# Vision transformer layer with patch embedding, attention and mixture of experts

A Trainium2 kernel in raw Bass, and a series of changes to it. Each change is traced through the code, then its result is given.

The kernel embeds 32 images as 64 patches of 128 channels, adds a class token per image, and applies attention with relative position terms followed by eight routed experts. The engines run separate instruction streams that are written out in full, and counting semaphores such as `o_ok`, `x2T_ps` and `gelu_ok` order them. All matmul results pass through eight PSUM banks that are reused from phase to phase: `REL_BANKS` and `OP_BANKS` for attention, `bank[7]` for the transposed second normalisation, and `h_bank` for expert hidden units. In the expert phase TensorE interleaves `turn2`, `router` and `up`, ScalarE interleaves `norm2`, `evac_x2` and `gelu`, and VectorE computes the low parts of the split activations in `low`. Small filler matmuls from `keep_warm` keep TensorE busy between dependent steps.

## The inputs

The reference program's inputs, by name, type and shape:

~~~text
x: float32 [32, 1, 128, 128]
cls_tok: float32 [1, 1, 128]
L0_tok_W1_w: float32 [128, 256]
L0_tok_W1_b: float32 [128]
L0_tok_W1_sw: float32 [128, 256]
L0_tok_W1_sb: float32 [128]
L0_tok_W2_w: float32 [128, 256]
L0_tok_W2_b: float32 [128]
L0_tok_W2_sw: float32 [128, 256]
L0_tok_W2_sb: float32 [128]
L0_tok_W3_w: float32 [128, 128]
L0_tok_W3_b: float32 [128]
L0_tok_eps_in1: float32 [256]
L0_tok_eps_out1: float32 [128]
L0_tok_eps_in2: float32 [256]
L0_tok_eps_out2: float32 [128]
L0_attn_Wq: float32 [128, 128]
L0_attn_bq: float32 [128]
L0_attn_Wk: float32 [128, 128]
L0_attn_bk: float32 [128]
L0_attn_Wv: float32 [128, 128]
L0_attn_bv: float32 [128]
L0_attn_Wo: float32 [128, 128]
L0_attn_bo: float32 [128]
L0_attn_rel_k: float32 [137, 16]
L0_attn_rel_v: float32 [137, 16]
L0_ffn_Wr: float32 [8, 128]
L0_ffn_br: float32 [8]
L0_ffn_W1: float32 [8, 128, 256]
L0_ffn_b1: float32 [8, 256]
L0_ffn_W2: float32 [8, 256, 128]
L0_ffn_b2: float32 [8, 128]
~~~

## The kernel

This version passes the check below. Parts that the changes do not touch are left out, as marked.

~~~python
from contextlib import ExitStack
import numpy as np
import concourse.bass as bass
from concourse import mybir
ALU = mybir.AluOpType
ACT = mybir.ActivationFunctionType
AX_X = mybir.AxisListType.X
F32 = mybir.dt.float32
F32R = mybir.dt.float32r
P = 128
IMG = 32
NPATCH = 64
PAIRS = IMG // 2
TOK = IMG * NPATCH
C = 128
PIX = 256
H, HD = 8, 16
PJ = H // 2
HALF = P // 2
QC = NPATCH + 1
E = 8
FH = 256
BLK = 512
NBLK = TOK // BLK
TPB = BLK // P
MAX_REL = 68
SCALE = 1.0 / float(np.sqrt(C))
EPS = 1e-5
ALL = TOK + IMG
NT = PAIRS + 1
FB = ALL // 5
K_ID, K_PE, K_E8, K_VM, K_E8T = 0, 128, 256, 384, 512
K_PM, K_HP, K_KP, K_PR, K_PRIO = 640, 644, 646, 648, 664
K_ALL = 672
V_B1, V_SB1, V_EO1, V_B2, V_SB2, V_EO2, V_BQ, V_BK, V_BV, V_FB1 = 0, 1, 2, 3, 4, 5, 6, 7, 8, 9
NVEC = V_FB1 + E * FH // P
M_W3, M_WR, M_RK, M_RV, M_XC = 0, 128, 136, 265, 330
M_ALL = 331
IN_BANKS = (6, 7, 0, 1)
Y_BANKS = (3, 5, 4, 5)
OP_BANKS = (1, 2, 3, 5)
REL_BANKS = (4, 5, 6, 0)
CLS = 128 + M_ALL
def constants():
    p = np.arange(P)[:, None]
    c = np.arange(P)[None, :]
    k = np.zeros((P, K_ALL), np.float32)
    k[:, K_ID:K_ID + P] = p == c
    pos = np.arange(NPATCH, dtype=np.float32)[:, None]
    div = np.exp(np.arange(0, C, 2, dtype=np.float32) * np.float32(-np.log(10000.0) / C))
    ang = pos * div
    pe = np.stack([np.sin(ang), np.cos(ang)], axis=-1).reshape(NPATCH, C)
    k[:, K_PE:K_PE + C] = np.concatenate([pe, pe], axis=0)
    k[:, K_E8:K_E8 + P] = p // HD == c % H
    k[:, K_VM:K_VM + P] = p % 2 == (c // HD) % 2
    k[:, K_E8T:K_E8T + P] = p % H == c // HD
    k[:, K_PM:K_PM + 2] = (p // 32) % 2 == np.arange(2)
    k[:, K_HP:K_HP + 2] = (p // HD) % 2 == np.arange(2)
    k[:, K_KP:K_KP + 2] = p // NPATCH == np.arange(2)
# ... lines 60 to 62 left out
def vit_kernel(nc, consts, x, cls_tok, W1_w, W1_b, W1_sw, W1_sb, W2_w, W2_b, W2_sw, W2_sb, W3_w, W3_b,
               eps_in1, eps_out1, eps_in2, eps_out2, Wq, bq, Wk, bk, Wv, bv, Wo, bo, rel_k, rel_v,
               Wr, br, fW1, fb1, fW2, fb2, out):
    with ExitStack() as ctx:
        def sb(name, cols, parts=P):
            return ctx.enter_context(nc.sbuf_tensor(name, [parts, cols], F32))
        def sem(name):
            return ctx.enter_context(nc.semaphore(name))
        banks = ctx.enter_context(nc.psum_tensor("banks", [P, 8 * 512], F32))
# ... lines 72 to 75 left out
        PT = region_c[:, :].rearrange("p (j b q) -> p j b q", j=PJ, b=IMG)
        gate = region_c[:, 2 * TOK:3 * TOK]
        region_d = sb("region_d", 2 * 2 * ALL)
        QP = region_d[:, 0:2 * TOK].rearrange("p (j b q) -> p j b q", j=2, b=IMG)
        QPf = region_d[:, 0:2 * TOK].rearrange("p (j t) -> p j t", j=2)
        HB = region_d[:, :].rearrange("p (u s t) -> p u s t", u=2, s=2)
# ... lines 82 to 88 left out
        QT = sb("QT", ALL)
        xn2T = QT
        KT = sb("KT", NT * P)
        acc = KT[:, :].rearrange("p (t c) -> p t c", t=NT)
        h0 = sb("h0", TOK)
        h0v = h0[:, :].rearrange("p (t c) -> p t c", c=C)
# ... lines 95 to 97 left out
        SP = [region_e[:, 520 * i:520 * i + 520] for i in range(4)]
        xnT = sb("xnT", TOK)
        OT = xnT
# ... lines 101 to 103 left out
        VBD = vbd[:, :].rearrange("p (b c) -> p b c", b=IMG)
        RVBD = sb("RVBD", QC * 32)
        RV = RVBD[:, :].rearrange("p (q s d) -> p q s d", q=QC, s=2)
        stb = sb("stb", 1024)
        ST = [stb[:, 0:512], stb[:, 512:1024]]
# ... lines 109 to 116 left out
        RKB = relk_bd[:, :].rearrange("p (r s) -> p r s", s=2)
# ... lines 118 to 135 left out
        nb = sb("nb", 4)
        stats = sb("stats", NT * 6)
        mv = sb("mv", NT * 2)
        ve = sb("ve", NT)
        rstd = sb("rstd", NT)
        nmr = sb("nmr", NT)
        mhalf = sb("mhalf", 4)
        clsv = sb("clsv", 8)
# ... lines 144 to 150 left out
        ptt = sb("ptt", NPATCH)
        top = sb("top", 2 * H)
        ntop = sb("ntop", 2 * H)
        esum = sb("esum", 2 * H)
        rsum = sb("rsum", 2 * H)
        nSc = sb("nSc", PAIRS * H)
        PcA = sb("PcA", PAIRS * H)
        lg = sb("lg", NT * E)
        rt = sb("rt", 4 * NT * E)
        rs_ = sb("rs_", 2 * NT)
        combT = vbd[:, 0:5 * P]
        combP = vbd[:, 5 * P:10 * P]
        comb = combP.rearrange("p (t e) -> p t e", e=32)
        early = ExitStack()
        region_a = early.enter_context(nc.sbuf_tensor("region_a", [P, 8192], F32))
        xraw = region_a[:, 0:4096].rearrange("p (s n) -> p s n", s=2)
        xperm = region_a[:, 4096:8192]
        A2 = region_a[:, :].rearrange("p (j b q) -> p j b q", j=PJ, b=IMG)
        region_b = early.enter_context(nc.sbuf_tensor("region_b", [P, 4096], F32))
        xT = region_b[:, :].rearrange("p (r t) -> p r t", r=2)
        KM = region_b[:, :].rearrange("p (t s) -> p t s", s=2)
        early.close()
        w1_sb = sb("w1_sb", E * FH)
        w2_all = sb("w2_all", E * 2 * C)
        w2_sb = w2_all[:, :].rearrange("p (e s d) -> p e s d", e=E, s=2)
        w1_hi, w1_lo, x_hi, x_lo = (ctx.enter_context(nc.sbuf_tensor(n, [P, w], F32R)) for n, w in (
            ("w1_hi", E * FH), ("w1_lo", E * FH), ("x_hi", ALL), ("x_lo", ALL)))
        names = """d_const d_rows d_bias d_w1 d_w2 d_x0 d_x1 d_x2 d_small d_rel d_rvd d_attn d_ffn d_fw1 d_out w1hi_ok w1_split
        xlo_ok xloD_ok xhi_ok vec_ps vecs_ok eo_act ei_act wn_ok wnT_ps wnT_okA wnT_ok cls_n misc_ps misc_ok nb_ok d_w0
        d_cls d_w3 xperm_ok xT_ps xT_evA xT_evD g_ps gate_ok  in_ps xi_ok y_ps h0_ok ve_ok
        rstd_ok xn_ok xnT_ps xnT_ok vz_ok q_ps k_ps v_ps QT_ok KT_ok QP_ok KM_ok VBD_ok cls_ps clsv_ok a2_ps
        a2_evA a2_evD kcq_ok tc_ok q0z_ok q0_ok tcT_ps tc_red c0_ps cx_ok cexp_ok p0d_ok p0T_ps ptc_ok pc_m ve_c
        rstd_c s1_ps st_ok s_ps top_ok dc_ok e_ok r_ok half_ok pn_ok pc_ok pt_ps pt_ok w1_ps w1_ev rep_ok pcT_ps pcx_ok
        w2_ps o_ok oc_ok op_ps opc_ps h1_ok h1a_ok h1c_ok ve2_ok rstd2_ok xn2_ok x2T_ps x2T_ok  lg_ps
        lg_ok lexp_ok comb_ok cT_ps cT_ok base_ps acc_ok h_ps gelu_ok y2_ps cz_ok lz_ok cb_ok h0o_ok d_h0s d_h0q nm_ok nmr_ok relkb_ok dve_c dve_m act_c
        pool_c""".split()
        S = {n: sem(n) for n in names}
        def chain(eng, name):
            n = [0]
            def link(ins):
                n[0] += 1
                ins.then_inc(S[name], 1)
                eng.wait_ge(S[name], n[0])
            return link
        UNITS = [(e, blk, s) for blk in range(5) for e in range(2) for s in range(2)]
        UNITS += [(e, blk, s) for e in range(2, E) for blk in range(5) for s in range(2)]
        unit = {u: i for i, u in enumerate(UNITS)}
        def h_bank(i):
            return i % 4 if i < 12 else 5 + i - 12 if i < 14 else (i - 2) % 4
        def h_before(i):
            return i - 3 if i < 12 else 0 if i < 14 else i - 5 if i < 18 else i - 3
        def out_expert(e, g):
            return 5 + 5 * e + g
        def out_bank(u):
            return 4 + u % 4
        def a2_bank(i, g):
            return (2 if i % 2 == 0 else 0) + g
# ... lines 208 to 211 left out
        def _(sp_):
# ... lines 213 to 216 left out
            for r, b in ((V_EO1, eps_out1), (V_EO2, eps_out2), (V_B1, W1_b), (V_SB1, W1_sb), (V_B2, W2_b),
                         (V_SB2, W2_sb)):
                sp_.dma_start(rows[r:r + 1, :], b.unsqueeze(0)).then_inc(S["d_rows"], 16)
            for i, w in enumerate((W2_w, W2_sw)):
                sp_.dma_start(wprep[:, 2 + i, :], w).then_inc(S["d_w2"], 16)
            sp_.dma_start(xraw[:, 1, :], xv[1]).then_inc(S["d_x2"], 16)
            for i, w in enumerate((Wq, Wk, Wv, Wo)):
                sp_.dma_start(wqkvo[:, i * C:(i + 1) * C], w).then_inc(S["d_attn"], 16)
            for par in range(2):
                src = bass.AP(tensor=rel_v.tensor, offset=rel_v.offset + 5 * HD, ap=[[HD, NPATCH], [1, QC * HD]])
                sp_.dma_start(region_d[NPATCH * par:NPATCH * par + NPATCH, 3072:3072 + QC * HD], src).then_inc(S["d_rvd"], 16)
            ov = out.rearrange("(r b) t c -> b t r c", b=2)
            oq = out[:, 1:QC, :].rearrange("b (t f) c -> f b t c", f=4)
# ... lines 230 to 238 left out
            sp_.dma_start(w1_sb[:, :].rearrange("p (e h) -> p e h", e=E), fW1.rearrange("e d h -> d e h"))\
                .then_inc(S["d_fw1"], 16)
            sp_.dma_start(w2_sb, fW2.rearrange("e (s h) d -> h e s d", s=2)).then_inc(S["d_ffn"], 16)
            for g in range(5):
                sp_.wait_ge(S["acc_ok"], 5 + 5 * (E - 1) + g + 1)
                if g < 4:
                    for f in range(4):
                        sp_.dma_start(oq[f][:, 4 * g:4 * g + 4, :],
                                      acc[32 * f:32 * f + 32, 4 * g:4 * g + 4, :]).then_inc(S["d_out"], 16)
                else:
                    sp_.dma_start(out[:, 0, :], acc[0:IMG, PAIRS, :]).then_inc(S["d_out"], 16)
            sp_.wait_ge(S["d_out"], 16 * 17)
        @block.gpsimd
        def _(pool):
            g = nc.gpsimd
            link = chain(pool, "pool_c")
            g.dma_start(rows[V_FB1:NVEC, :], fb1.rearrange("e (s h) -> (e s) h", s=2)).then_inc(S["d_bias"], 16)
            for r, b in ((V_BQ, bq), (V_BK, bk), (V_BV, bv)):
                g.dma_start(rows[r:r + 1, :], b.unsqueeze(0)).then_inc(S["d_bias"], 16)
            g.dma_start(clsr[0:IMG, :], cls_tok.rearrange("a b c -> (a b) c").to_broadcast([IMG, C]))\
                .then_inc(S["d_cls"], 16)
            g.dma_start(w3[:, :], W3_w).then_inc(S["d_w3"], 16)
            g.dma_start(rel_rows[:, 0:C].rearrange("p (h d) -> p h d", h=H),
                        relk8[4:132].to_broadcast([P, H, HD])).then_inc(S["d_rel"], 16)
            g.dma_start(rel_rows[0:1, C:2 * C].rearrange("p (h d) -> p h d", h=H),
                        relk8[132:133].to_broadcast([1, H, HD])).then_inc(S["d_rel"], 16)
            g.dma_start(rel_rows[0:65, 2 * C:3 * C].rearrange("p (h d) -> p h d", h=H),
                        relv8[4:69].to_broadcast([65, H, HD])).then_inc(S["d_rel"], 16)
            g.dma_start(wr[0:E, :], Wr).then_inc(S["d_rel"], 16)
            g.dma_start(posb[:, :], W3_b.unsqueeze(0).to_broadcast([P, C])).then_inc(S["d_small"], 16)
            g.dma_start(bob[:, :], bo.unsqueeze(0).to_broadcast([P, C])).then_inc(S["d_small"], 16)
            g.dma_start(brb[:, :], br.unsqueeze(0).to_broadcast([P, E])).then_inc(S["d_small"], 16)
            for c in range(4):
                g.dma_start(b2s[32 * c:32 * c + E, :], fb2).then_inc(S["d_small"], 16)
            link(g.memset(mhalf[:, :], -0.5))
            g.memset(vbd[:, :], 0.0).then_inc(S["vz_ok"], 1)
# ... lines 275 to 277 left out
            def deviation(n):
                pool.wait_ge(S["ve_ok"], n + 1)
                g.tensor_tensor(rstd[:, n * TPB:(n + 1) * TPB], ve[:, n * TPB:(n + 1) * TPB], mhalf[:, :],
                                ALU.pow).then_inc(S["rstd_ok"], 1)
# ... lines 282 to 295 left out
            for n in range(NBLK):
                class_key(n)
            pool.wait_ge(S["d_small"], 112)
            for n in range(NBLK):
                hv = h0[:, n * BLK:(n + 1) * BLK].rearrange("p (t c) -> p t c", c=C)
                ins = g.tensor_tensor(hv, hv, bob[:, :].unsqueeze(1).to_broadcast([P, TPB, C]), ALU.add)
            ins.then_inc(S["h0o_ok"], 1)
            g.memset(lg[:, PAIRS * E:NT * E], 0.0).then_inc(S["lz_ok"], 1)
            g.tensor_tensor(clsr[0:IMG, :], clsr[0:IMG, :], bob[0:IMG, :], ALU.add).then_inc(S["cb_ok"], 1)
            def difference(p):
                o = slice(8 * (p % 2), 8 * (p % 2) + 8)
                pool.wait_ge(S["top_ok"], p + 1)
                if p >= 4:
                    pool.wait_ge(S["pc_ok"], p - 3)
                g.tensor_tensor(SP[p % 4][:, 512:520], ntop[:, o], nSc[:, p * H:(p + 1) * H], ALU.subtract)\
                    .then_inc(S["dc_ok"], 1)
            def normalised(p):
                pool.wait_ge(S["r_ok"], p + 1)
                e_, r_ = SP[p % 4], rsum[:, 8 * (p % 2):8 * (p % 2) + 8]
                js = PJ if p < PAIRS - 1 else PJ // 2
                ev = e_[:, 0:P * js].rearrange("p (j s k) -> p j s k", j=js, s=2)
                rv = r_[:, 0:2 * js].rearrange("p (j s) -> p j s", j=js).unsqueeze(3).to_broadcast([P, js, 2, NPATCH])
                g.tensor_tensor(ev, ev, rv, ALU.mult).then_inc(S["pn_ok"], 1)
                g.tensor_tensor(PcA[:, p * H:(p + 1) * H], e_[:, 512:520], r_, ALU.mult).then_inc(S["pc_ok"], 1)
            def repeat(u):
                pool.wait_ge(S["pc_ok"], 2 * u + 2)
                if u >= 2:
                    pool.wait_ge(S["pcT_ps"], u - 1)
                g.tensor_copy(pc_rep[:, 2 * (u % 2):2 * (u % 2) + 2, :, :].rearrange("p r h d -> p (r h) d"),
                              PcA[:, 16 * u:16 * u + 16].unsqueeze(2).to_broadcast([P, 16, HD]))\
                    .then_inc(S["rep_ok"], 1)
            for p in range(PAIRS + 2):
                if p < PAIRS:
                    difference(p)
                if p >= 2:
                    normalised(p - 2)
                    if p % 2 == 1:
                        repeat((p - 3) // 2)
            pool.wait_ge(S["w1hi_ok"], 1)
            g.tensor_tensor(w1_lo[:, :], w1_sb[:, :], w1_hi[:, :].bitcast(F32), ALU.subtract).then_inc(S["w1_split"], 1)
            def deviation2(n):
                m, w = (P, TPB) if n < NBLK else (IMG, 1)
                t = slice(n * TPB, n * TPB + w)
                pool.wait_ge(S["ve2_ok"], n + 1)
                g.tensor_tensor(rstd[0:m, t], ve[0:m, t], mhalf[0:m, 0:w], ALU.pow).then_inc(S["rstd2_ok"], 1)
                pool.wait_ge(S["rstd2_ok"], n + 1)
                pool.wait_ge(S["nm_ok"], n + 1)
                g.tensor_tensor(nmr[0:m, t], nmr[0:m, t], rstd[0:m, t], ALU.mult).then_inc(S["nmr_ok"], 1)
# ... lines 344 to 349 left out
        def _(act):
            a = nc.scalar
            link = chain(act, "act_c")
            a.dma_start(kc[:, :], consts).then_inc(S["d_const"], 16)
            for i, v in enumerate((eps_in1, eps_in2)):
                a.dma_start(ei[:, i * PIX:(i + 1) * PIX], v.unsqueeze(0).to_broadcast([P, PIX]))\
                    .then_inc(S["d_w1"], 16)
            def evac_xT(t):
                act.wait_ge(S["xT_ps"], t + 1)
                s, r, jh = t // 4, (t // 2) % 2, t % 2
                dst = xT[:, r, s * 1024:(s + 1) * 1024].rearrange("p (m g j) -> p g m j", g=2, j=4)[:, jh]
                a.activation(dst, bank[t % 2][:, :].rearrange("p (j m) -> p m j", j=4), ACT.Copy)\
                    .then_inc(S["xT_evA"], 1)
            def mish(n):
                b = slice(n * BLK, (n + 1) * BLK)
                if n == 0:
                    act.wait_ge(S["nb_ok"], 1)
                act.wait_ge(S["g_ps"], n + 1)
                a.activation(gate[:, b], bank[4 + n % 2][:, :], ACT.Mish, bias=nb[:, 0:1]).then_inc(S["gate_ok"], 1)
            def root_sign(i):
                b = slice(i * PIX, (i + 1) * PIX)
                link(a.activation(ei_root[:, b], ei[:, b], ACT.Abs))
                a.activation(ei_root[:, b], ei_root[:, b], ACT.Sqrt).then_inc(S["ei_act"], 1)
                a.activation(ei_sign[:, b], ei[:, b], ACT.Sign).then_inc(S["ei_act"], 1)
            a.preload_act_table_set("sqrt_and_others")
            for i, w in enumerate((W1_w, W1_sw)):
                a.dma_start(wprep[:, i, :], w).then_inc(S["d_w0"], 16)
            act.wait_ge(S["d_w1"], 32)
            root_sign(0)
            act.wait_ge(S["vecs_ok"], 1)
# ... lines 380 to 396 left out
            def evac_xn(n):
                b = slice(n * BLK, (n + 1) * BLK)
                act.wait_ge(S["xnT_ps"], n + 1)
                a.activation(xnT[:, b], bank[2 + n % 2][:, :], ACT.Copy).then_inc(S["xnT_ok"], 1)
            def evac_qk(n):
                b = slice(n * BLK, (n + 1) * BLK)
                act.wait_ge(S["q_ps"], n + 1)
                a.activation(QT[:, b], bank[6][:, :], ACT.Identity, bias=vecs[:, V_BQ:V_BQ + 1])\
                    .then_inc(S["QT_ok"], 1)
                act.wait_ge(S["k_ps"], n + 1)
                a.activation(KT[:, b], bank[7][:, :], ACT.Identity, bias=vecs[:, V_BK:V_BK + 1])\
                    .then_inc(S["KT_ok"], 1)
            def evac_v(n):
# ... lines 410 to 419 left out
                last.then_inc(S["VBD_ok"], 1)
            for n in range(NBLK):
                evac_xn(n)
                if n:
# ... lines 424 to 458 left out
            a.preload_act_table_set("gelu_and_others")
            act.wait_ge(S["d_fw1"], 16)
            a.activation(w1_hi[:, :], w1_sb[:, :], ACT.Copy).then_inc(S["w1hi_ok"], 1)
            def evac_x2(n):
                m = BLK if n < NBLK else IMG
                act.wait_ge(S["x2T_ps"], n + 1)
                a.activation(x_hi[:, n * BLK:n * BLK + m], bank[7][:, 0:m], ACT.Copy).then_inc(S["xhi_ok"], 1)
                a.activation(xn2T[:, n * BLK:n * BLK + m], bank[7][:, 0:m], ACT.Copy).then_inc(S["x2T_ok"], 1)
            def gelu(i):
                e, blk, s = UNITS[i]
                act.wait_ge(S["h_ps"], i + 1)
                if e >= 2 and i % 10 == 0:
                    act.wait_ge(S["y2_ps"], 5 * (e - 1))
                v = V_FB1 + 2 * e + s
                a.activation(HB[:, e % 2, s, blk * FB:(blk + 1) * FB], bank[h_bank(i)][:, 0:FB], ACT.Gelu,
                             bias=vecs[:, v:v + 1]).then_inc(S["gelu_ok"], 1)
            def norm2(n):
                act.wait_ge(S["nmr_ok"], n + 1)
                if n >= 2:
                    act.wait_ge(S["x2T_ps"], n - 1)
                m = P if n < NBLK else IMG
                for i in range(TPB if n < NBLK else 1):
                    t = n * TPB + i
                    last = a.activation(ST[n % 2][0:m, i * C:(i + 1) * C], KT[0:m, t * C:(t + 1) * C], ACT.Identity,
                                        bias=nmr[0:m, t:t + 1], scale=rstd[0:m, t:t + 1])
                last.then_inc(S["xn2_ok"], 1)
            norm2(0)
            evac_x2(0)
            norm2(1)
            for i in range(2):
                gelu(i)
            evac_x2(1)
            norm2(2)
            for i in range(2, 4):
                gelu(i)
            evac_x2(2)
            norm2(3)
            norm2(4)
            for i in range(4, 6):
                gelu(i)
            evac_x2(3)
            for i in range(6, 8):
                gelu(i)
            evac_x2(4)
            for i in range(8, 10):
                gelu(i)
            act.wait_ge(S["lg_ok"], 1)
            a.activation(lg[:, :], lg[:, :], ACT.Exp).then_inc(S["lexp_ok"], 1)
            a.preload_act_table_set("gelu_and_others")
            for i in range(10, 18):
                gelu(i)
            act.wait_ge(S["cT_ps"], 1)
            a.activation(combT[:, 0:4 * P], bank[5][:, :], ACT.Copy).then_inc(S["cT_ok"], 1)
            a.activation(combT[0:IMG, 4 * P:4 * P + IMG], bank[6][0:IMG, 0:IMG], ACT.Copy).then_inc(S["cT_ok"], 1)
            for i in range(18, 10 * E):
                gelu(i)
        @block.vector
        def _(dve):
            v = nc.vector
            link = chain(dve, "dve_c")
            def mark(ins):
                marks[0] += 1
                ins.then_inc(S["dve_m"], 1)
                return marks[0]
            def after(n):
                dve.wait_ge(S["dve_m"], n)
            marks = [0]
            def permute(s, half):
                dve.wait_ge(S[f"d_x{half if s == 0 else 2}"], 16)
                o = (2 * s + half) * 1024
                v.tensor_copy(xperm[:, o:o + 1024].rearrange("p (j r c) -> p r j c", j=8, r=8),
                              xraw[:, s, half * 1024:(half + 1) * 1024].rearrange("p (r j c) -> p r j c", r=8, j=8))\
                    .then_inc(S["xperm_ok"], 1)
            def evac_xT(t):
                dve.wait_ge(S["xT_ps"], t + 1)
                s, r, jh = t // 4, (t // 2) % 2, t % 2
                dst = xT[:, r, s * 1024:(s + 1) * 1024].rearrange("p (m g j) -> p g m j", g=2, j=4)[:, jh]
                v.tensor_copy(dst, bank[t % 2][:, :].rearrange("p (j m) -> p m j", j=4)).then_inc(S["xT_evD"], 1)
# ... lines 537 to 545 left out
            for w in range(2):
                dve.wait_ge(S["d_w2" if w else "d_w0"], 32)
                if w == 1:
                    evac_xT(3)
# ... lines 550 to 570 left out
            evac_xT(7)
            dve.wait_ge(S["d_rvd"], 32)
            for s in range(2):
                v.tensor_scalar(RV[:, :, s, :], rvd, kc[:, K_KP + s:K_KP + s + 1], None, ALU.mult)
            dve.wait_ge(S["d_small"], 112)
            link(v.tensor_tensor(posb[:, :], posb[:, :], kc[:, K_PE:K_PE + C], ALU.add))
            def inner(n):
                b = slice(n * BLK, (n + 1) * BLK)
                dve.wait_ge(S["in_ps"], n + 1)
                dve.wait_ge(S["gate_ok"], n + 1)
                v.scalar_tensor_tensor(xi[:, b], bank[IN_BANKS[n]][:, :], nb[:, 1:2], gate[:, b], op0=ALU.add,
                                       op1=ALU.mult).then_inc(S["xi_ok"], 1)
            def embed(n):
                b = slice(n * BLK, (n + 1) * BLK)
                dve.wait_ge(S["y_ps"], n + 1)
                v.tensor_tensor(h0[:, b].rearrange("p (t c) -> p t c", c=C),
                                bank[Y_BANKS[n]][:, :].rearrange("p (t c) -> p t c", c=C),
                                posb[:, :].unsqueeze(1).to_broadcast([P, TPB, C]), ALU.add)\
                    .then_inc(S["h0_ok"], 1)
                dve.wait_ge(S["h0_ok"], n + 1)
                moments(h0, n, TPB, P, "ve_ok")
            def moments(src, n, w, m, done):
# ... lines 593 to 602 left out
                v.tensor_scalar(ve[0:m, n * TPB:n * TPB + w], both[:, :, 1],
                                EPS, None, ALU.add).then_inc(S[done], 1)
            def normalise(src, n, w, m, wait, done, read, count):
                dve.wait_ge(S[wait], n + 1)
                if count > 0:
                    dve.wait_ge(S[read], count)
                for i in range(w):
                    t = n * TPB + i
                    last = v.tensor_scalar(ST[n % 2][0:m, i * C:(i + 1) * C], src[0:m, t * C:(t + 1) * C],
                                           mv[0:m, 2 * t:2 * t + 1], rstd[0:m, t:t + 1], ALU.subtract, ALU.mult)
                last.then_inc(S[done], 1)
            def masked_queries(n):
                b = slice(n * BLK, (n + 1) * BLK)
                dve.wait_ge(S["QT_ok"], n + 1)
                for j in range(2):
                    last = v.tensor_scalar(QPf[:, j, b], QT[:, b], kc[:, K_PM + j:K_PM + j + 1], None, ALU.mult)
                last.then_inc(S["QP_ok"], 1)
            def masked_keys(n):
                b = slice(n * BLK, (n + 1) * BLK)
                dve.wait_ge(S["KT_ok"], n + 1)
                for s in range(2):
                    last = v.tensor_scalar(KM[:, b, s], KT[:, b], kc[:, K_HP + s:K_HP + s + 1], None, ALU.mult)
                last.then_inc(S["KM_ok"], 1)
            def norm1(n):
                normalise(h0, n, TPB, P, "rstd_ok", "xn_ok", "xnT_ps", n - 1)
# ... lines 628 to 660 left out
            def red(g):
                dve.wait_ge(S["tcT_ps"], g + 1)
                v.tensor_reduce(Sc[:, g * 32:g * 32 + 32], bank[4 + g][:, :].rearrange("p (m d) -> p m d", d=HD), axis=AX_X,
                                op=ALU.add).then_inc(S["tc_red"], 1)
# ... lines 665 to 682 left out
            def softmax(p, r, new, u):
# ... lines 684 to 693 left out
                if p is not None:
# ... lines 695 to 698 left out
                    v.scalar_tensor_tensor(ntop[:, o], top[:, o], -SCALE, nSc[:, p * H:(p + 1) * H], op0=ALU.mult,
                                           op1=ALU.min).then_inc(S["top_ok"], 1)
                if r is not None:
                    after(total)
# ... lines 703 to 711 left out
            def probs(p):
                dve.wait_ge(S["pt_ps"], p + 1)
                v.tensor_copy(PT[:, :, 2 * p:2 * p + 2, 0:NPATCH],
                              bank[4 + p % 2][:, :].rearrange("p (j b q) -> p j b q", j=PJ, b=2)).then_inc(S["pt_ok"], 1)
            cv = cx[:, :].rearrange("p (b k) -> p b k", b=2)
            m2, c00, r2 = sml[:, 2:4], sml[:, 4:5], sml[:, 6:8]
            def class_scores():
                dve.wait_ge(S["c0_ps"], 1)
                cps = bank[7][:, 0:P].rearrange("p (b k) -> p b k", b=2)
                v.tensor_copy(c00, bank[7][:, P:P + 1])
                link(v.tensor_reduce(m2, cps, axis=AX_X, op=ALU.max))
                link(v.tensor_scalar(m2, m2, c00, None, ALU.max))
                v.tensor_tensor(cv[:, :, 0:NPATCH], cps, m2.unsqueeze(2).to_broadcast([P, 2, NPATCH]), ALU.subtract)
                v.tensor_scalar(cv[:, :, NPATCH], m2, -1.0, c00, ALU.mult, ALU.add).then_inc(S["cx_ok"], 1)
# ... lines 726 to 753 left out
            def outputs(u):
                dve.wait_ge(S["w1_ps"], u + 1)
                o = bank[6 + u % 2][:, 0:4 * QC].rearrange("p (b q) -> p b q", b=4)
                dve.wait_ge(S["pcx_ok"], u + 1)
                v.scalar_tensor_tensor(OTq[:, :, 4 * u:4 * u + 4].rearrange("p q b -> p b q"), o[:, :, 0:NPATCH],
                                       vecs[:, V_BV:V_BV + 1], own(u), op0=ALU.add, op1=ALU.add)
                v.tensor_copy(OTc[:, 4 * u:4 * u + 4], o[:, :, NPATCH]).then_inc(S["w1_ev"], 1)
            def own(u):
                return tmpx[:, 256 * (u % 2):256 * (u % 2) + 256].rearrange("p (b q) -> p b q", q=NPATCH)
# ... lines 763 to 790 left out
                    outputs((p - 7) // 2)
            dve.wait_ge(S["w1_ev"], 8)
            def attended(n):
                dve.wait_ge(S["w2_ps"], n + 1)
                o = OT[:, n * BLK:(n + 1) * BLK]
                v.tensor_tensor(o, bank[REL_BANKS[n]][:, :], o, ALU.add).then_inc(S["o_ok"], 1)
            def attended_class():
                dve.wait_ge(S["w2_ps"], 5)
                link(v.scalar_tensor_tensor(OTc[:, :], bank[4][:, 0:IMG], vecs[:, V_BV:V_BV + 1], OTc[:, :],
                                            op0=ALU.add, op1=ALU.add))
                v.scalar_tensor_tensor(OTc[:, :], bank[4][:, IMG:2 * IMG], clsv[:, 5:6], OTc[:, :], op0=ALU.mult,
                                       op1=ALU.add).then_inc(S["oc_ok"], 1)
            def residual(n):
                if n < NBLK:
                    dve.wait_ge(S["d_h0q"], 64)
                    dve.wait_ge(S["op_ps"], n + 1)
                    b = slice(n * BLK, (n + 1) * BLK)
                    v.tensor_tensor(KT[:, b], bank[OP_BANKS[n]][:, :], h0[:, b], ALU.add)\
                        .then_inc(S["h1_ok"], 1)
                    dve.wait_ge(S["h1_ok"], n + 1)
                    moments(KT, n, TPB, P, "ve2_ok")
                else:
                    dve.wait_ge(S["h1c_ok"], 1)
                    moments(KT, n, 1, IMG, "ve2_ok")
            def low(n):
                b = slice(n * BLK, n * BLK + (BLK if n < NBLK else IMG))
                dve.wait_ge(S["xhi_ok"], n + 1)
                dve.wait_ge(S["x2T_ok"], n + 1)
                v.tensor_tensor(x_lo[:, b], xn2T[:, b], x_hi[:, b].bitcast(F32),
                                ALU.subtract).then_inc(S["xlo_ok"], 1)
            attended(0)
            attended(1)
            residual(0)
            attended(2)
            residual(1)
            low(0)
            attended(3)
            attended_class()
            residual(2)
            low(1)
            residual(3)
            dve.wait_ge(S["opc_ps"], 1)
            v.tensor_tensor(KT[0:IMG, TOK:TOK + C], bank[6][0:IMG, 0:C], clsr[0:IMG, :], ALU.add)\
                .then_inc(S["h1c_ok"], 1)
            residual(4)
            low(2)
            v.memset(combP, 0.0).then_inc(S["cz_ok"], 1)
            low(3)
            low(4)
            lv = lg[:, :].rearrange("p (t e) -> p t e", e=E)
            full = [P, NT, E]
            ra, rb, rc, rd = (rt[:, i * NT * E:(i + 1) * NT * E].rearrange("p (t e) -> p t e", e=E) for i in range(4))
            cb = comb[:, 0:NT, 0:E]
            m1 = rs_[:, 0:NT]
            prio = kc[:, K_PRIO:K_PRIO + E].unsqueeze(1).to_broadcast(full)
            def over(r):
                return r.unsqueeze(2).to_broadcast(full)
            dve.wait_ge(S["cz_ok"], 1)
            dve.wait_ge(S["lz_ok"], 1)
            dve.wait_ge(S["lg_ps"], 5)
            lp = bank[4][:, 256:256 + NT * E].rearrange("p (t e) -> p t e", e=E)
            v.tensor_tensor(lv[:, 0:PAIRS, :], lp[:, 0:PAIRS, :],
                            brb[:, :].unsqueeze(1).to_broadcast([P, PAIRS, E]), ALU.add)
            link(v.tensor_tensor(lv[0:IMG, PAIRS, :], lp[0:IMG, PAIRS, :], brb[0:IMG, :], ALU.add))
# ... lines 855 to 857 left out
            link(v.tensor_reduce(m1, lv, axis=AX_X, op=ALU.add))
            link(v.reciprocal(rs_[:, NT:2 * NT], m1))
            link(v.tensor_tensor(ra, lv, over(rs_[:, NT:2 * NT]), ALU.mult))
            link(v.tensor_reduce(m1, ra, axis=AX_X, op=ALU.max))
            link(v.tensor_tensor(rb, ra, over(m1), ALU.is_equal))
# ... lines 863 to 872 left out
            v.tensor_tensor(cb, ra, rd, ALU.mult).then_inc(S["comb_ok"], 1)
            accv = KT[:, 0:TOK].rearrange("p (g c d) -> p g c d", g=4, c=4)
            def base(u):
                dve.wait_ge(S["base_ps"], u + 1)
                if u < 4:
                    v.tensor_tensor(accv[:, :, u], bank[out_bank(u)].rearrange("p (g d) -> p g d", g=4),
                                    accv[:, :, u], ALU.add).then_inc(S["acc_ok"], 1)
                else:
                    v.tensor_tensor(acc[0:IMG, PAIRS, :], bank[out_bank(u)][0:IMG, 0:C], acc[0:IMG, PAIRS, :],
                                    ALU.add).then_inc(S["acc_ok"], 1)
# ... lines 883 to 897 left out
        def _(pe):
            t_ = nc.tensor
            def mm(o, l, r, start=True, stop=True):
                return t_.matmul(o, l, r, start=start, stop=stop)
# ... lines 902 to 910 left out
            def embed1(w, n):
                b = slice(n * BLK, (n + 1) * BLK)
                if n >= 2 and w == 0:
                    pe.wait_ge(S["gate_ok"], n - 1)
                if w == 0 and n % 2 == 0:
                    pe.wait_ge(S["xT_evA"], n + 2)
                    pe.wait_ge(S["xT_evD"], n + 2)
                o = bank[4 + n % 2] if w == 0 else bank[IN_BANKS[n]]
                mm(o[:, :], WnT[:, w, 0, :], xT[:, 0, b], True, False)
                mm(o[:, :], WnT[:, w, 1, :], xT[:, 1, b], False, True)\
                    .then_inc(S["g_ps" if w == 0 else "in_ps"], 1)
            def keep_warm(times, spare=7):
                for _ in range(times):
                    mm(bank[spare][:, 0:P], ident, ident)
            pe.wait_ge(S["d_const"], 16)
            keep_warm(2)
            for t in range(2):
                patches(t)
            pe.wait_ge(S["d_rows"], 16 * 6)
            pe.wait_ge(S["d_bias"], 16 * 4)
            t_.transpose(bank[2][:, 0:NVEC], rows[0:NVEC, :], ident[0:NVEC, 0:NVEC]).then_inc(S["vec_ps"], 1)
            keep_warm(5)
            for t in range(2, 4):
                patches(t)
            def turn_weights(w):
                pe.wait_ge(S["wn_ok"], w + 1)
                for r in range(2):
                    last = t_.transpose(bank[3][:, (2 * w + r) * P:(2 * w + r + 1) * P],
                                        wn[:, w, r * P:(r + 1) * P], ident)
                last.then_inc(S["wnT_ps"], 1)
# ... lines 941 to 950 left out
            pe.wait_ge(S["d_w3"], 16)
            pe.wait_ge(S["d_rel"], 64)
            pe.wait_ge(S["cls_n"], 1)
            o = bank[2][:, 128:128 + M_ALL]
# ... lines 955 to 1004 left out
            pe.wait_ge(S["misc_ok"], 1)
            pe.wait_ge(S["d_attn"], 64)
            mm(bank[2][:, CLS:CLS + 1], wq, xcT)
            mm(bank[2][:, CLS + 1:CLS + 2], wk, xcT)
# ... lines 1009 to 1028 left out
            def turn_cls(n):
                pe.wait_ge(S["tc_ok"], n + 1)
                for i in range(TPB):
                    t = n * TPB + i
                    last = t_.transpose(bank[4 + n][:, i * P:(i + 1) * P], tc_[:, t * P:(t + 1) * P], ident)
                last.then_inc(S["tcT_ps"], 1)
# ... lines 1035 to 1125 left out
            for p in range(PAIRS + 5):
# ... lines 1127 to 1143 left out
                if PAIRS <= p < PAIRS + 2:
                    if p == PAIRS:
                        pe.wait_ge(S["pcx_ok"], 5)
                    keep_warm(5 if p == PAIRS else 3, spare=0)
                if p >= PAIRS - 1 and p % 2 == 1:
                    turn_pc((p - 5) // 2)
# ... lines 1150 to 1154 left out
            def relative(n, part):
                if n == 2:
                    pe.wait_ge(S["w1_ev"], 8)
                if n == 3:
                    pe.wait_ge(S["pcx_ok"], 8)
                for i in part:
                    q = 16 * n + i
                    for j in range(PJ):
                        last = mm(bank[REL_BANKS[n]][32 * j:32 * j + 32, i * IMG:(i + 1) * IMG],
                                  RVBD[:, 32 * (63 - q):32 * (63 - q) + 32], PT[:, j, :, q])
                if 15 in part:
                    last.then_inc(S["w2_ps"], 1)
            def relative_class():
                mm(bank[4][:, IMG:2 * IMG], kc[:, K_E8T:K_E8T + P], p0x[:, :])
                for j in range(PJ):
                    last = mm(bank[4][32 * j:32 * j + 32, 0:IMG], RVBD[:, 32 * NPATCH:32 * NPATCH + 32],
                              PT[:, j, :, NPATCH])
                last.then_inc(S["w2_ps"], 1)
            def project(n):
                pe.wait_ge(S["o_ok"], n + 1)
                if n == 0:
                    pe.wait_ge(S["pcx_ok"], 8)
                for i in range(TPB):
                    t = n * TPB + i
                    last = mm(bank[OP_BANKS[n]][:, i * C:(i + 1) * C], OT[:, t * P:(t + 1) * P], wo)
                last.then_inc(S["op_ps"], 1)
            def turn2(n):
                pe.wait_ge(S["xn2_ok"], n + 1)
                if n:
                    pe.wait_ge(S["x2T_ok"], n)
                for i in range(TPB if n < 4 else 1):
                    m = P if n < 4 else IMG
                    last = t_.transpose(bank[7][:, i * P:i * P + m], ST[n % 2][0:m, i * C:(i + 1) * C], ident[0:m, 0:m])
                last.then_inc(S["x2T_ps"], 1)
            def up(e, blk):
                for s in range(2):
                    i = unit[e, blk, s]
                    if h_before(i) > 0:
                        pe.wait_ge(S["gelu_ok"], h_before(i))
                    w = slice(e * FH + s * P, e * FH + (s + 1) * P)
                    t = slice(blk * FB, (blk + 1) * FB)
                    o = bank[h_bank(i)][:, 0:FB]
                    mm(o, w1_hi[:, w], x_hi[:, t], True, False)
                    mm(o, w1_lo[:, w], x_hi[:, t], False, False)
                    mm(o, w1_hi[:, w], x_lo[:, t], False, True).then_inc(S["h_ps"], 1)
            def router(n):
                pe.wait_ge(S["x2T_ok"], n + 1)
                for t in range(4 * n, 4 * n + TPB if n < NBLK else NT):
                    m = P if t < PAIRS else IMG
                    last = mm(bank[4][0:m, 256 + t * E:256 + (t + 1) * E], xn2T[:, t * P:t * P + m], WrT)
                last.then_inc(S["lg_ps"], 1)
            early, late = range(0, 8), range(8, 16)
            def filled(n, part):
                for i in range(part[0], part[-1] + 1, 4):
                    relative(n, range(i, i + 4))
                    keep_warm(1, spare=3)
            filled(0, range(16))
            filled(1, early)
            project(0)
            relative(1, late)
            relative(2, early)
            project(1)
            relative(2, late)
            relative(3, early)
            project(2)
            turn2(0)
            relative(3, late)
            relative_class()
            pe.wait_ge(S["h1_ok"], 1)
            keep_warm(2, spare=1)
            project(3)
            pe.wait_ge(S["oc_ok"], 1)
            mm(bank[6][0:IMG, 0:C], OTc[:, :], wo).then_inc(S["opc_ps"], 1)
            pe.wait_ge(S["w1_split"], 1)
            pe.wait_ge(S["o_ok"], 4)
            pe.wait_ge(S["xlo_ok"], 1)
            up(0, 0)
            turn2(1)
            router(0)
            pe.wait_ge(S["h1_ok"], 3)
            up(1, 0)
            pe.wait_ge(S["xlo_ok"], 2)
            up(0, 1)
            turn2(2)
            router(1)
            up(1, 1)
            pe.wait_ge(S["xlo_ok"], 3)
            up(0, 2)
            turn2(3)
# ... lines 1244 to 1247 left out
            turn2(4)
            pe.wait_ge(S["xlo_ok"], 4)
            up(0, 3)
            router(3)
            router(4)
            up(1, 3)
            pe.wait_ge(S["xlo_ok"], 5)
            up(0, 4)
            def down(e, g):
                need = min(5, ((g + 1) * BLK + FB - 1) // FB)
                pe.wait_ge(S["gelu_ok"], unit[e, need - 1, 1] + 1)
                u = out_expert(e, g)
# ... lines 1260 to 1266 left out
                last.then_inc(S["y2_ps"], 1)
            pe.wait_ge(S["d_ffn"], 16)
            pe.wait_ge(S["gelu_ok"], 14)
            pe.wait_ge(S["comb_ok"], 1)
            pe.wait_ge(S["x2T_ok"], 5)
            for g in range(4):
                t_.transpose(bank[5][:, g * P:(g + 1) * P], combP[:, g * P:(g + 1) * P], ident)
            t_.transpose(bank[6][0:IMG, 0:IMG], combP[0:IMG, 4 * P:4 * P + IMG], ident[0:IMG, 0:IMG])\
                .then_inc(S["cT_ps"], 1)
            pe.wait_ge(S["d_small"], 112)
            pe.wait_ge(S["cT_ok"], 2)
            def base(c, g, m=P):
                r = slice(32 * c, 32 * c + E)
                o = bank[out_bank(c)][0:m, g * P:(g + 1) * P] if g < 4 else bank[out_bank(4)][0:m, 0:C]
                return mm(o, combT[r, g * P:g * P + m], b2s[r, :])
# ... lines 1282 to 1295 left out
_NAMES = ['x', 'cls_tok'] + ['L0_tok_' + n for n in (
# ... lines 1297 to 1300 left out
def kernel(**inputs):
# ... lines 1302 to 1307 left out
    for name in ["consts"] + _NAMES:
        a = constants() if name == "consts" else _np.ascontiguousarray(inputs[name])
        arrays[f"in_{name}"] = a
        args.append(nc.dram_tensor(f"in_{name}", a.shape, _mybir.dt.from_np(a.dtype), kind="ExternalInput").ap())
    args.append(nc.dram_tensor("out_0", (IMG, QC, C), _mybir.dt.float32, kind="ExternalOutput").ap())
# ... lines 1313 to 1316 left out
~~~

## The check

Each version is built for the chip and then run in the instruction-level simulator with its race detector on. The run must end, and the outputs must be finite and agree with the reference within bounds. A version can fail by a data race (a PSUM bank conflict among them), a semaphore race, a deadlock, NaN or inf, wrong values, a read of memory that it has not written, or a refusal by the build. The simulator fills memory that was never written with NaN and refuses most reads of bytes that still belong to an earlier tile.

## Change 1, to the kernel above

~~~diff
--- before.py
+++ after.py
@@ -494,10 +494,8 @@
             evac_x2(2)
             norm2(3)
             norm2(4)
-            for i in range(4, 6):
-                gelu(i)
             evac_x2(3)
-            for i in range(6, 8):
+            for i in range(4, 8):
                 gelu(i)
             evac_x2(4)
             for i in range(8, 10):
~~~

On the scalar engine, `evac_x2(3)` moves ahead of `gelu(4)` and `gelu(5)`, which now run in one loop with `gelu(6)` and `gelu(7)`. Two things are to be checked: whether the tensor engine can reach `turn2(3)` and raise `x2T_ps` to 4 with only the `gelu_ok` counts issued before `evac_x2(3)`, and whether each `h_bank` is still read by its `gelu` before `up` rewrites it.

`UNITS` numbers the first twenty units by block, so `up(0, 0)`, `up(1, 0)`, `up(0, 1)`, `up(1, 1)` and `up(0, 2)` issue units 0 to 9 in pairs. For `i < 12`, `h_before(i)` is `i - 3`: unit 7 needs `gelu_ok` at 4 and unit 8 needs 5. TensorE issues `up(0, 2)`, which holds unit 8, before `turn2(3)`.

ScalarE has issued `gelu(0)` to `gelu(3)` when it comes to `evac_x2(3)`, so `gelu_ok` stands at 4. `evac_x2(3)` waits for `x2T_ps` at 4, and the fourth increment is that of `turn2(3)`. `turn2(3)` sits behind unit 8, unit 8 waits for the increment of `gelu(4)`, and `gelu(4)` sits behind `evac_x2(3)`. The circle is closed.

`h_bank(i)` is `i % 4` here, so unit 8 reuses the bank of unit 4. The `gelu` calls keep their order, and ScalarE's queue is strict FIFO by the Trainium skill's page PSUM — Partial Sum Buffer, so a count of 5 does cover `gelu(4)`. No bank is overwritten early; both engines stop instead.

Verdict: it deadlocks.

Result: the version deadlocked.

~~~text
DeadlockException: Deadlock detected!
simulate(): machine quiescent with 29 timeline(s) still parked — deadlock:
  core 0 I-1486: parked on SemWait { wait: SyncWait { sync_type: semaphore, id: 119, ant_name: Some("xhi_ok"), wait_mode: sem_ge_imm, wait_value: Some(4), wait_reg: None }, receive_overhead_ns: 11 }
  core 0 I-2990: parked on DeviceAcquire { device: Engine { engine: PE, component: WAIT_STAGE }, role: OTHER, parts: DeviceParts { mask: 65535, mode: 0 } }
  core 0 I-2990: parked on SemWait { wait: SyncWait { sync_type: semaphore, id: 218, ant_name: Some("gelu_ok"), wait_mode: sem_ge_imm, wait_value: Some(5), wait_reg: None }, receive_overhead_ns: 29 }
  core 0 I-2991: parked on DeviceAcquire { device: Engine { engine: PE, component: WAIT_STAGE }, role: OTHER, parts: DeviceParts { mask: 65535, mode: 0 } }
[cut]
~~~

## Change 2, to the kernel above

~~~diff
--- before.py
+++ after.py
@@ -818,13 +818,16 @@
                 dve.wait_ge(S["x2T_ok"], n + 1)
                 v.tensor_tensor(x_lo[:, b], xn2T[:, b], x_hi[:, b].bitcast(F32),
                                 ALU.subtract).then_inc(S["xlo_ok"], 1)
+            def norm2(n):
+                w, m = (TPB, P) if n < NBLK else (1, IMG)
+                normalise(KT, n, w, m, "rstd2_ok", "xn2D_ok", "x2T_ps", n - 1)
             attended(0)
             attended(1)
             residual(0)
             attended(2)
             residual(1)
+            attended(3)
             low(0)
-            attended(3)
             attended_class()
             residual(2)
             low(1)
~~~

On the vector engine, `attended(3)` now precedes `low(0)`, and a function `norm2`, which names `xn2D_ok`, is defined. Two things are to be checked: whether the tensor engine can bring `w2_ps` to 4 without needing `xlo_ok` from `low(0)`, and whether the traced code never looks up `xn2D_ok`, a name absent from the printed `names`.

`attended(3)` waits for `w2_ps` at 4, which `relative(3, late)` raises. Ahead of it TensorE waits for `o_ok` at 1, 2 and 3 in `project(0)` to `project(2)`, for `w1_ev` and `pcx_ok` at 8, and for `xn2_ok` at 1 in `turn2(0)`. The three `o_ok` counts come from `attended(0)` to `attended(2)`. `xn2_ok` comes from ScalarE's `norm2(0)`, fed through Pool by the moments of `residual(0)`. All these VectorE calls precede `attended(3)`. TensorE first waits for `xlo_ok` after `project(3)`, so `low(0)` is not needed.

The swapped calls share no data: `attended(3)` reads `bank[0]` and updates `OT`, while `low(0)` reads `xn2T` and `x_hi` and writes `x_lo`. Before `up(0, 0)` writes banks 0 and 1, TensorE still waits for both `xlo_ok` at 1 and `o_ok` at 4.

`normalise` looks up `S[done]` only when it runs. The diff adds the definition of `norm2` and no call. The scalar block's `norm2` is local to that block's function and no shared one is printed, so VectorE code that already built has no such name to call. `xn2D_ok` is never looked up.

Verdict: it passes the check.

Result: the version passed the check.

## Change 3, to the kernel above

~~~diff
--- before.py
+++ after.py
@@ -494,10 +494,8 @@
             evac_x2(2)
             norm2(3)
             norm2(4)
-            for i in range(4, 6):
-                gelu(i)
             evac_x2(3)
-            for i in range(6, 8):
+            for i in range(4, 8):
                 gelu(i)
             evac_x2(4)
             for i in range(8, 10):
@@ -1182,6 +1180,7 @@
                 pe.wait_ge(S["xn2_ok"], n + 1)
                 if n:
                     pe.wait_ge(S["x2T_ok"], n)
+                    pe.wait_ge(S["xlo_ok"], n)
                 for i in range(TPB if n < 4 else 1):
                     m = P if n < 4 else IMG
                     last = t_.transpose(bank[7][:, i * P:i * P + m], ST[n % 2][0:m, i * C:(i + 1) * C], ident[0:m, 0:m])
~~~

`evac_x2(3)` moves ahead of `gelu(4)` and `gelu(5)` on the scalar engine, and `turn2(n)` additionally waits for `xlo_ok` to reach `n`. Two things are to be checked: whether each `xlo_ok` count is reachable before its `turn2` without later tensor-engine work, and whether every `gelu_ok` count needed by `up` calls preceding `turn2(3)` comes from a `gelu` issued before `evac_x2(3)`.

`turn2(1)`, `turn2(2)` and `turn2(3)` now wait for `xlo_ok` at 1, 2 and 3. TensorE already waits for these counts before `up(0, 0)`, `up(0, 1)` and `up(0, 2)`, which come ahead of them. `low(0)` to `low(2)` need `evac_x2(0)` to `evac_x2(2)`, fed by `turn2(0)` to `turn2(2)`. `turn2(4)` waits for 4, from `low(3)`, which depends on `turn2(3)`. Each count rests on earlier TensorE work, so the added wait closes no circle.

The `up` calls before `turn2(3)` issue units 0 to 9, two per call. `h_before(i)` is `i - 3`, so unit 8, the first of `up(0, 2)`, needs `gelu_ok` at 5. Ahead of `evac_x2(3)` ScalarE issues only `gelu(0)` to `gelu(3)`, which gives 4.

`evac_x2(3)` waits for `x2T_ps` at 4, the increment of `turn2(3)`. `turn2(3)` is queued behind unit 8, unit 8 waits for `gelu(4)`, and `gelu(4)` is queued behind `evac_x2(3)`. Neither engine can move, and VectorE halts in `low(3)`, which waits for `xhi_ok` at 4.

Verdict: it deadlocks.

Result: the version deadlocked.

~~~text
DeadlockException: Deadlock detected!
simulate(): machine quiescent with 29 timeline(s) still parked — deadlock:
  core 0 I-1486: parked on SemWait { wait: SyncWait { sync_type: semaphore, id: 119, ant_name: Some("xhi_ok"), wait_mode: sem_ge_imm, wait_value: Some(4), wait_reg: None }, receive_overhead_ns: 11 }
  core 0 I-2992: parked on DeviceAcquire { device: Engine { engine: PE, component: WAIT_STAGE }, role: OTHER, parts: DeviceParts { mask: 65535, mode: 0 } }
  core 0 I-2992: parked on SemWait { wait: SyncWait { sync_type: semaphore, id: 218, ant_name: Some("gelu_ok"), wait_mode: sem_ge_imm, wait_value: Some(5), wait_reg: None }, receive_overhead_ns: 29 }
  core 0 I-2993: parked on DeviceAcquire { device: Engine { engine: PE, component: WAIT_STAGE }, role: OTHER, parts: DeviceParts { mask: 65535, mode: 0 } }
[cut]
~~~
